# A change to a kernel

A Trainium2 kernel in raw Bass. Each change is traced through the code before it is run; then its result is given, and at the end why.

## The inputs

From the reference program:

~~~python
kernel_name = 'mk_gnn_preln_d4_gnn_r16_704b61'
~~~

The reference program's inputs, by name, type and shape:

~~~text
x: float32 [512, 512]
src: int32 [16384]
dst: int32 [16384]
edge_type_2: int32 [16384]
edge_weight: float32 [16384]
node_vec1: float32 [512, 1]
L0_gnn_W_gcn: float32 [2, 512, 512]
L0_gnn_b_gcn: float32 [2, 512]
L0_gnn_W_mlp: float32 [2, 512, 512]
L0_gnn_b_mlp: float32 [2, 512]
L1_gnn_f_w1: float32 [64, 16]
L1_gnn_f_b1: float32 [16]
L1_gnn_f_w2: float32 [16, 16]
L1_gnn_f_b2: float32 [16]
L1_gnn_s1_w: float32 [4, 16, 512]
L1_gnn_s1_b: float32 [4, 512]
L1_gnn_b1_w: float32 [4, 16, 512]
L1_gnn_b1_b: float32 [4, 512]
L1_gnn_wq: float32 [4, 512, 512]
L1_gnn_bq: float32 [4, 512]
L1_gnn_wk: float32 [4, 512, 512]
L1_gnn_bk: float32 [4, 512]
L1_gnn_wv: float32 [4, 512, 512]
L1_gnn_bv: float32 [4, 512]
L1_gnn_wo: float32 [4, 512, 512]
L1_gnn_bo: float32 [4, 512]
L1_gnn_s2_w: float32 [4, 16, 512]
L1_gnn_s2_b: float32 [4, 512]
L1_gnn_b2_w: float32 [4, 16, 512]
L1_gnn_b2_b: float32 [4, 512]
L1_gnn_m_w1: float32 [4, 512, 512]
L1_gnn_m_b1: float32 [4, 512]
L1_gnn_m_w2: float32 [4, 512, 512]
L1_gnn_m_b2: float32 [4, 512]
L2_gnn_W: float32 [512, 512]
L2_gnn_b: float32 [512]
L2_gnn_diffusion_weights: float32 [4]
L3_gnn_basis1: float32 [30, 512, 512]
L3_gnn_att1: float32 [2, 30]
L3_gnn_gate_w1: float32 [2, 512, 1]
L3_gnn_root1: float32 [512, 512]
L3_gnn_bias1: float32 [512]
L3_gnn_basis2: float32 [30, 512, 512]
L3_gnn_att2: float32 [2, 30]
L3_gnn_gate_w2: float32 [2, 512, 1]
L3_gnn_root2: float32 [512, 512]
L3_gnn_bias2: float32 [512]
~~~

## The kernel

This version passes the check below. Parts that the changes do not touch are left out, as marked.

~~~python
from contextlib import ExitStack
import concourse.bass as bass
from concourse import mybir
ALU = mybir.AluOpType
ACT = mybir.ActivationFunctionType
AX = mybir.AxisListType
F32 = mybir.dt.float32
F32R = mybir.dt.float32r
I32 = mybir.dt.int32
I16 = mybir.dt.int16
U8 = mybir.dt.uint8
P = 128
NODES = 512
D = 512
NT = NODES // P
# ... lines 16 to 23 stand in the diff
FREQS = 32
# ... lines 25 to 30 stand in the diff
SCALE = DH ** -0.5
# ... lines 32 to 34 left out
class Tiles:
    def __init__(self, names, base, banks=RING):
        self.at = {n: j for j, n in enumerate(names)}
        self.base, self.n, self.banks = base, len(names), banks
        self.end = base + len(names)
    def bank(self, name):
        return self.at[name] % self.banks
def l1_order():
# ... lines 43 to 52 left out
    o += [("o", 0)] + ln("b", 0) + [("o", 1)] + ln("b", 1) + [("Tb", 0), ("o", 2)] + ln("b", 2)
# ... lines 54 to 67 stand in the diff
        order1 = l1_order()
        n1 = Tiles(order1, cnt.end)
        assert n1.n % RING == 0
        PER = n1.n
        n2 = Tiles([("T", t) for t in range(4)] + [("A", k, t) for k in range(STEPS + 1) for t in range(4)],
# ... lines 73 to 83 left out
        hi2, e = highs([n for n in n2.at if n[0] == "T" or n[1] < STEPS], HI1 + BLOCKS * PERH)
# ... lines 85 to 91 stand in the diff
        sel = sb("sel", [P, 7, P], F32R)
        stk = sb("stk", [P, NODES], F32R)
# ... lines 94 to 112 left out
        gwh = sb("gwh", [P, 2, KT, 2], F32R)
# ... lines 114 to 119 stand in the diff
        cg = ExitStack()
        craw = sb("craw", [P, 2, D], ctx=cg)
        cond = sb("cond", [P, 4, D], F32R, ctx=cg)
        braw = sb("braw", [P, D], ctx=cg)
        brow = sb("brow", [P, D], F32R, ctx=cg)
# ... lines 125 to 130 stand in the diff
        efl = sb("efl", [P, 3, P], ctx=ec2)
        srcT = sb("srcT", [P, ET], ctx=ec2)
# ... lines 133 to 146 stand in the diff
        rnd = sb("rnd", [2 * FREQS, NODES], ctx=ec2)
# ... lines 148 to 156 left out
        An_l = sb("An_l", [P, NT, NODES], F32R, ctx=ec)
# ... lines 158 to 164 stand in the diff
        diag = sb("diag", [P, NT, P], ctx=ec)
# ... lines 166 to 177 left out
        oT_h = sb("oT_h", [P, HEADS, NODES], F32R, ctx=c1)
# ... lines 179 to 185 stand in the diff
        cg.close()
# ... lines 187 to 195 left out
        c3 = ExitStack()
        Z_h = sb("Z_h", [P, 2, NT, D], F32R, ctx=c3)
        Z_l = sb("Z_l", [P, 2, NT, D], F32R, ctx=c3)
        C_h = sb("C_h", [P, 2, NT, NODES], F32R, ctx=c3)
        C_l = sb("C_l", [P, 2, NT, NODES], F32R, ctx=c3)
# ... lines 201 to 203 left out
        y3 = sb("y3", [P, NT, D], ctx=c3y)
# ... lines 205 to 213 stand in the diff
        small_loaded = sem("small_loaded")
        x_loaded = sem("x_loaded")
        edges_loaded = sem("edges_loaded")
        tile_ready = sem("tile_ready")
        tile_taken = sem("tile_taken")
# ... lines 219 to 232 stand in the diff
        deg_step = sem("deg_step")
# ... lines 234 to 237 left out
        weight_loaded = [sem(f"weight_loaded{s}") for s in range(2)]
        weight_hi = sem("weight_hi")
        weight_lo = sem("weight_lo")
# ... lines 241 to 254 left out
        braw_loaded = sem("braw_loaded")
        brow_hi = sem("brow_hi")
        brow_ready = sem("brow_ready")
# ... lines 258 to 262 left out
        c_hi = sem("c_hi")
        c_ready = sem("c_ready")
# ... lines 265 to 268 left out
        def rows(ap):
            return ap.rearrange("(t p) n -> p t n", p=P)
        W1 = 4
        W2 = W1 + 6 * BLOCKS
        W3 = W2 + 1
        slot = lambda w: (w + 2) % 3
        def last_use(w):
            if w < W1:
                return n0.base + n0.at[(("U", "H")[w % 2], w // 2, 3)]
            if w < W2:
                i, j = divmod(w - W1, 6)
                return n1.base + i * PER + n1.at[(("v", "q", "k", "o", "M", "X")[j], 3)]
            if w == W2:
# ... lines 282 to 299 stand in the diff
                sp.dma_start(dst, src, allow_slow_non_contiguous=True).then_inc(small_loaded, 16)
# ... lines 301 to 317 left out
            def load_cond(b, n, ready):
                if ready is not None:
                    sp.wait_ge(cond_ready, ready)
                for k in range(2):
                    w_, b_ = l1[("s", "b")[k] + f"{n + 1}_w"], l1[("s", "b")[k] + f"{n + 1}_b"]
                    for g in range(3):
                        sp.dma_start(craw[32 * g:32 * g + COND, k, :],
                                     w_[bass.ds(b, 1)].rearrange("a c d -> (a c) d")).then_inc(cond_loaded, 16)
                    sp.dma_start(craw[96:98, k, :], b_[bass.ds(b, 1)].broadcast_to([2, D])).then_inc(cond_loaded, 16)
# ... lines 327 to 382 stand in the diff
            sp.wait_ge(out_stored, 16 * NT)
        @block.gpsimd
        def _(pool):
            g = nc.gpsimd
            for clear in (bias_raw, fw2, cb, craw, braw, ones, half, zero_l, minus_low, minus_loww, ident, quarter):
                v = clear[:].bitcast(F32) if clear is zero_l else clear[:]
                last = g.memset(v, 1.0 if clear is ones else -0.5 if clear is half else 0.0)
# ... lines 390 to 404 left out
            g.affine_select(out=ident[:], in_=ident[:], compare_op=ALU.not_equal, fill=1.0, base=0,
                            pattern=[[-1, P]], channel_multiplier=1)
# ... lines 407 to 412 stand in the diff
            g.iota(freq[FREQS:2 * FREQS, :], [[0, 1]], base=1, channel_multiplier=1, allow_small_or_imprecise_dtypes=True
# ... lines 414 to 445 left out
            for w in range(W3 + 3, W3 + 6):
                low_weight(w, slot(w), w % 2)
# ... lines 448 to 460 stand in the diff
                act.wait_ge(tile_ready, base + (T.at[name] + 1))
                src = bank(T, name)
# ... lines 463 to 468 stand in the diff
            a.activation(whiT[:], ring[:, pre.bank("tab"), 3 * P:4 * P], ACT.Copy).then_inc(whi_ready, 1)
            act.wait_ge(tile_taken, pre.base + pre.at["z1"] + 1)
# ... lines 471 to 480 stand in the diff
            for m in range(NT):
                act.wait_ge(deg_step, 7 + m)
                a.activation(An_h[:, m, :], Araw[:, m, :], ACT.Copy).then_inc(deg_act, 1)
            for l in range(2):
# ... lines 485 to 491 left out
                for t in range(NT):
# ... lines 493 to 496 left out
                    if l == 0:
                        act.wait_ge(leaky_ready, t + 1)
                        a.activation(hb_h[1][:, t, :], hv[:, t % 2, :], ACT.Copy).then_inc(hi_ready, 1)
# ... lines 500 to 511 stand in the diff
                    for j in range(NT):
                        act.wait_ge(tile_taken, after(("s", h, j)))
# ... lines 514 to 538 left out
                hwi(6, after(("o", NT - 1)))
# ... lines 540 to 545 stand in the diff
            for t in range(NT):
                high(n2, n2.base, ("A", 0, t), cur_h[:, 0, t, :])
            hw(W3 + 2)
            for k in range(1, STEPS):
# ... lines 550 to 557 stand in the diff
                act.wait_ge(tile_ready, n3.base + n3.at[("g", l)] + 1)
                a.activation(ge[:], ring[:, n3.bank(("g", l)), 0:2 * NT], ACT.Exp, scale=-1.0).then_inc(gate_exp, 1)
                act.wait_ge(gate_step, l + 1)
                for r in range(2):
                    for t in range(NT):
                        high(n3, n3.base, ("Z", l, r, t), Z_h[:, r, t, :], ACT.Identity,
                             scale=gate[:, 2 * t + r:2 * t + r + 1])
# ... lines 565 to 571 left out
        def _(dve):
            v = nc.vector
            def f(ap):
                return ap.bitcast(F32)
            def bank(T, name):
                return ring[:, T.bank(name), :]
            def ready(T, base, name):
                dve.wait_ge(tile_ready, base + (T.at[name] + 1))
            def taken(T, base, name):
                dve.wait_ge(tile_taken, base + (T.at[name] + 1))
# ... lines 582 to 610 left out
            dve.wait_ge(sel_step, 3)
# ... lines 612 to 617 stand in the diff
            dve.wait_ge(sel_step, 6)
            v.scalar_tensor_tensor(bias_rows[:], f(bias_rows[:]), minus_odd[:], bias_raw[:], ALU.mult, ALU.add).then_inc(sel_step, 1)
# ... lines 620 to 626 left out
            v.tensor_tensor(noise[:], noise[:], rnd[:], ALU.subtract).then_inc(emb_step, 1)
            dve.wait_ge(whi_ready, 1)
# ... lines 629 to 637 stand in the diff
            v.tensor_scalar(sil[0][:], sil[0][:], 1.0, None, ALU.add).then_inc(emb_step, 1)
# ... lines 639 to 643 left out
            v.tensor_scalar(xn_c := macc[:, 0, 0:NODES], bank(pre, "z2"), cb[:], None, ALU.add).then_inc(tile_taken, 1)
# ... lines 645 to 648 left out
            def split_cond(n, count):
# ... lines 650 to 652 left out
                v.scalar_tensor_tensor(cond[:, 2 * n:2 * n + 2, :], f(cond[:, 2 * n:2 * n + 2, :]), minus_loww[:], craw[:],
                                       ALU.mult, ALU.add).then_inc(cond_ready, 1)
# ... lines 655 to 710 stand in the diff
            for t in range(NT):
# ... lines 712 to 730 left out
            for m in range(NT):
                dve.wait_ge(deg_act, m + 1)
                v.tensor_tensor(An_l[:, m, :], Araw[:, m, :], f(An_h[:, m, :]), ALU.subtract).then_inc(deg_step, 1)
            for l in range(2):
# ... lines 735 to 742 stand in the diff
                    dve.wait_ge(leaky_ready, 4 * l + t + 1)
                    if l == 0:
                        dve.wait_ge(hi_ready, hi0[("H", 0, t)] + 1)
# ... lines 746 to 751 stand in the diff
                ins.then_inc(cnt_step, 1)
                return step[0]
            for j in range(NT):
# ... lines 755 to 773 left out
                counted(v.reciprocal(rinv[:, j:j + 1], rowsum[:, 0, j:j + 1]))
# ... lines 775 to 780 stand in the diff
            for t in range(NT):
                norm_stats(x[:, t, :], t, NT + t)
            for t in range(NT):
                normalise(xl[:, t, :], x[:, t, :], t, NT + t)
# ... lines 785 to 790 stand in the diff
# ... lines 791 to 794 left out
                        dve.wait_ge(tile_taken, b + (n1.at[("X", t)] + 1 - PER))
# ... lines 796 to 819 left out
                def probs(h, j):
# ... lines 821 to 824 left out
                    v.tensor_scalar(yp[:, j, :], yp[:, j, :], rden[:, j:j + 1], hasedge[:, j:j + 1], ALU.mult,
                                    ALU.mult).then_inc(probs_ready, 1)
                def attend(h):
# ... lines 828 to 833 stand in the diff
# ... lines 834 to 841 left out
                v.scalar_tensor_tensor(brow[:], f(brow[:]), minus_odd[:], braw[:], ALU.mult, ALU.add).then_inc(brow_ready, 1)
                value(0)
# ... lines 844 to 866 stand in the diff
# ... lines 867 to 871 left out
# ... lines 872 to 878 stand in the diff
            for t in range(NT):
                v.tensor_tensor(x[:, t, :], x[:, t, :], xl[:, t, :], ALU.add).then_inc(l2_step, 1)
# ... lines 881 to 896 left out
            for k in range(1, STEPS + 1):
                for t in range(NT):
# ... lines 899 to 904 left out
                    ins = v.scalar_tensor_tensor(acc2[:, t, :], bank(n2, name), rdw[:, k - 1, t:t + 1], acc2[:, t, :], ALU.mult, ALU.add)
# ... lines 906 to 922 left out
            for t in range(NT):
                c = slice(t * P, (t + 1) * P)
# ... lines 925 to 931 stand in the diff
                taken(n3, n3.base, ("g", l))
# ... lines 933 to 947 left out
        def _(pe):
            te = nc.tensor
# ... lines 950 to 956 left out
            def taken(T, base, name):
                pe.wait_ge(tile_taken, base + (T.at[name] + 1))
            def multiply(out, pairs):
                for n, (l, r) in enumerate(pairs):
                    last = te.matmul(out, l, r, start=n == 0, stop=n == len(pairs) - 1)
# ... lines 962 to 964 left out
            def cols(ap, k, m):
# ... lines 966 to 970 left out
            def transposes(out, ins):
                for n, ap in enumerate(ins):
                    last = te.transpose(out[:, n * P:(n + 1) * P], ap, ident[:])
# ... lines 974 to 976 left out
# ... lines 977 to 1007 stand in the diff
            pe.wait_ge(pass_dve, NT)
            out = begin(mid, mid.base, "deg")
            for j in range(NT):
                last = multiply(out[:, 2 * j:2 * j + 2], [(cols(Araw, m, j), ones[:, 0:2]) for m in range(NT)])
# ... lines 1012 to 1014 left out
            for j in range(NT):
                last = te.matmul(out[:, j * P:(j + 1) * P], ones[:], diag[:, j, :], start=True, stop=True)
# ... lines 1017 to 1147 left out
            for l in range(2):
# ... lines 1149 to 1166 left out
                for m in range(NT):
# ... lines 1168 to 1172 left out
                    else:
                        pairs = [bias_to_rows(6, bias_rows)]
                        pairs += [p for k in range(KT) for p in three(cols(h, k, m), cols(hl, k, m), wrh[:, k, :], wrl[:, k, :])]
                        pairs += [p for r in range(2) for t in range(NT) for p in
                                  three(C_h[:, r, t, m * P:(m + 1) * P], C_l[:, r, t, m * P:(m + 1) * P], Z_h[:, r, t, :], Z_l[:, r, t, :])]
# ... lines 1178 to 1183 stand in the diff
_L2 = ["W", "b", "diffusion_weights"]
# ... lines 1185 to 1187 left out
def kernel(**inputs):
# ... lines 1189 to 1194 left out
    for name in _INS:
        a = _np.ascontiguousarray(inputs[name])
        arrays[f"in_{name}"] = a
# ... lines 1198 to 1207 stand in the diff
~~~

## The check

Each version is built for the chip and then run in the instruction-level simulator with its race detector on. The run must end, and the outputs must be finite and agree with the reference within bounds. A version can fail by a data race, a semaphore race, a deadlock, NaN or inf, wrong values, a read of memory that it has not written, or a refusal by the build. The simulator fills memory that was never written with NaN and refuses most reads of bytes that still belong to an earlier tile.

## Change 1, to the kernel above

~~~diff
--- before.py
+++ after.py
@@ -16,8 +16,9 @@
 KT = D // P
 EDGES = 16384
 ET = EDGES // P
-GRP = 2
-NG = ET // GRP
+BODY = 8
+TURNS = ET // BODY
+SLOTS = 4
 HEADS = 4
 DH = D // HEADS
 BLOCKS = 4
@@ -25,6 +26,7 @@
 PERIOD = 16
 COND = 16
 BASES = 30
+BSLOTS = 3
 STEPS = 3
 RING = 7
 EPS = 1e-5
@@ -54,14 +56,14 @@
     o += [("Tb", 1), ("o", 3)] + ln("b", 3) + [("Tb", 2), ("Tb", 3)]
     o += [("M", m) for m in range(KT)] + [("X", t) for t in range(NT)]
     return o
-def program(nc, x_d, src_d, dst_d, type_d, w_d, noise_d, l0, l1, l2, l3, out_d, mix_d):
+def program(nc, x_d, src_d, dst_d, type_d, w_d, noise_d, l0, l1, l2, l3, out_d, mix_d, ct_d):
     top = ExitStack()
     with top:
         def sb(name, shape, dt=F32, ctx=top):
             return ctx.enter_context(nc.sbuf_tensor(name, shape, dt))
         def sem(name):
             return top.enter_context(nc.semaphore(name))
-        pre = Tiles(["tab", "z1", "z2"], 0)
+        pre = Tiles(["tab", "flag", "z1", "z2"], 0)
         mid = Tiles(["deg", "dinv"], pre.end)
         n0 = Tiles([(s, l, t) for l in range(2) for s in ("G", "U", "H") for t in range(4)], mid.end)
         cnt = Tiles([("C", j) for j in range(NT)], n0.end)
@@ -85,7 +87,6 @@
         hi3, e = highs([n for n in n3.at if n[0] in ("T", "Z") or (n[0] == "R" and n[1] == 0)], e)
         x = sb("x", [P, NT, D])
         mask = sb("mask", [P, NT, NODES])
-        CT = [sb(f"CT{r}", [P, NT, NODES], I16) for r in range(2)]
         adj = sb("adj", [P, NT, NODES], U8)
         ident = sb("ident", [P, P])
         ones = sb("ones", [P, P])
@@ -114,6 +115,9 @@
         gwl = sb("gwl", [P, 2, KT, 2], F32R)
         ge = sb("ge", [P, 2 * NT])
         gate = sb("gate", [P, 2 * NT])
+        att = sb("att", [P, 2, 2, BASES])
+        bas = sb("bas", [P, BSLOTS, D])
+        macc = sb("macc", [P, 2, D])
         wraw = [sb(f"wraw{s}", [P, KT, D]) for s in range(2)]
         wh = [sb(f"wh{s}", [P, KT, D], F32R) for s in range(3)]
         wl = [sb(f"wl{s}", [P, KT, D], F32R) for s in range(3)]
@@ -125,6 +129,7 @@
         ec = ExitStack()
         Araw = sb("Araw", [P, NT, NODES], ctx=ec)
         Csum = sb("Csum", [P, NT, NODES], ctx=ec)
+        CT = [sb(f"CT{r}", [P, NT, NODES], I16, ctx=ec) for r in range(2)]
         ec2 = ExitStack()
         eint = sb("eint", [P, 3, P], I32, ctx=ec2)
         ewt = sb("ewt", [P, P], ctx=ec2)
@@ -133,14 +138,19 @@
         dstT = sb("dstT", [P, ET], ctx=ec2)
         whiT = sb("whiT", [P, ET], F32R, ctx=ec2)
         wloT = sb("wloT", [P, ET], ctx=ec2)
-        isr = [sb(f"isr{r}", [P, ET], ctx=ec2) for r in range(2)]
+        isr1 = sb("isr1", [P, ET], ctx=ec2)
         iota = sb("iota", [P, NODES], ctx=ec2)
         zero_l = sb("zero_l", [P, P], F32R, ctx=ec2)
-        ohs = sb("ohs", [P, 2, GRP, NODES], F32R, ctx=ec2)
-        ohd = sb("ohd", [P, 2, GRP, 4, P], F32R, ctx=ec2)
-        basis = [sb(f"basis{s}", [P, KT, D], ctx=ec2) for s in range(2)]
-        macc = sb("macc", [P, 2, KT * D], ctx=ec2)
-        att = sb("att", [P, 2, 2, BASES], ctx=ec2)
+        ohs = sb("ohs", [P, SLOTS, NODES], F32R, ctx=ec2)
+        ohd = sb("ohd", [P, SLOTS, 4, P], F32R, ctx=ec2)
+        eblk = sb("eblk", [P, P], I32, ctx=ec2)
+        hit = sb("hit", [P, NT, P], ctx=ec2)
+        tile_hit = sb("tile_hit", [P, NT], ctx=ec2)
+        turn_of = sb("turn_of", [P, 3, TURNS], ctx=ec2)
+        turn_hit = sb("turn_hit", [P, NT, TURNS], ctx=ec2)
+        pow2 = sb("pow2", [P, NT, TURNS], ctx=ec2)
+        bits_f = sb("bits_f", [P, NT], ctx=ec2)
+        turn_bits = sb("turn_bits", [P, NT], I32, ctx=ec2)
         bias_raw = sb("bias_raw", [P, D], ctx=ec2)
         selv = sb("selv", [P, 2, 7, P], ctx=ec2)
         noise = sb("noise", [2 * FREQS, NODES], ctx=ec2)
@@ -158,7 +168,7 @@
         hb_h = [sb(f"hb_h{i}", [P, NT, D], F32R, ctx=ec) for i in range(2)]
         hb_l = [sb(f"hb_l{i}", [P, NT, D], F32R, ctx=ec) for i in range(2)]
         D2 = sb("D2", [P, NODES], ctx=ec)
-        xn0 = sb("xn0", [P, NT, D], ctx=ec)
+        xn0 = mask
         slope = sb("slope", [P, 2, D], ctx=ec)
         hv = sb("hv", [P, 2, D], ctx=ec)
         dg = sb("dg", [P, 4, NT], ctx=ec)
@@ -179,7 +189,7 @@
         oT_l = sb("oT_l", [P, HEADS, NODES], F32R, ctx=c1)
         c1.close()
         cc = ExitStack()
-        Cskip = sb("Cskip", [P, 2 * NT, NODES], ctx=cc)
+        Cskip = sb("Cskip", [P, 3 * NT, NODES], ctx=cc)
         ctmp = [sb(f"ctmp{i}", [P, NODES], ctx=cc) for i in range(4)]
         rowsum = sb("rowsum", [P, 2, NT], ctx=cc)
         cc.close()
@@ -205,9 +215,10 @@
         c3y.close()
         hT_h.append(sb("hT_h1", [P, KT, NODES], F32R, ctx=c3))
         hT_l.append(sb("hT_l1", [P, KT, NODES], F32R, ctx=c3))
+        Cr = [sb(f"Cr{r}", [P, NT, NODES], I16, ctx=c3) for r in range(2)]
         c3.close()
         ring = top.enter_context(nc.psum_tensor("ring", [P, RING, 512], F32))
-        edge_ps = [ring[:, 4, :], ring[:, 5, :], ring[:, 6, :]]
+        edge_ps = [[ring[:, 4 - 3 * (m % 2) + j, :] for j in range(3)] for m in range(NT)]
         const_ready = sem("const_ready")
         const_step = sem("const_step")
         sel_step = sem("sel_step")
@@ -219,14 +230,19 @@
         hi_ready = sem("hi_ready")
         table_ready = sem("table_ready")
         whi_ready = sem("whi_ready")
+        flags_ready = sem("flags_ready")
+        dst_ready = sem("dst_ready")
         onehot_ready = sem("onehot_ready")
+        scaled_ready = sem("scaled_ready")
         onehot_used = sem("onehot_used")
         pass_ready = sem("pass_ready")
         pass_act = sem("pass_act")
         pass_dve = sem("pass_dve")
-        basis_loaded = [sem(f"basis_loaded{s}") for s in range(2)]
+        ct_stored = sem("ct_stored")
+        ct_loaded = sem("ct_loaded")
+        basis_loaded = [sem(f"basis_loaded{s}") for s in range(BSLOTS)]
         basis_used = sem("basis_used")
-        mixed = sem("mixed")
+        mix_clear = sem("mix_clear")
         mix_stored = sem("mix_stored")
         emb_step = sem("emb_step")
         emb_act = sem("emb_act")
@@ -282,18 +298,25 @@
                 return n2.base + n2.at[("A", 0, 3)]
             l, j = divmod(w - W3, 3)
             return n3.base + n3.at[("Z", l, j, 3) if j < 2 else ("R", l, 3)]
+        def block_weight(i, j):
+            return l1[("wv", "wq", "wk", "wo", "m_w1", "m_w2")[j]][bass.ds(i, 1)].rearrange("a (t p) n -> p (a t) n", p=P)
+        def weight_source(w):
+            if w < W1:
+                return rows(l0[("W_gcn", "W_mlp")[w % 2]][w // 2])
+            if w < W2:
+                return block_weight(*divmod(w - W1, 6))
+            if w == W2:
+                return rows(l2["W"])
+            l, j = divmod(w - W3, 3)
+            return mix_d[l, j].rearrange("p (k n) -> p k n", k=KT) if j < 2 else rows(l3["root"][l])
+        scales = [None, isr1[:], wloT[:], whiT[:].bitcast(F32)]
+        scaled_by_act = lambda u: 4 - u % 2
         @block.sync
         def _(sp):
             for t, d in enumerate((src_d, dst_d, type_d)):
                 sp.dma_start(eint[:, t, :], d.rearrange("(t p) -> t p", p=P)).then_inc(edges_loaded, 16)
             sp.dma_start(ewt[:], w_d.rearrange("(t p) -> t p", p=P)).then_inc(edges_loaded, 16)
             sp.dma_start(x[:], rows(x_d)).then_inc(x_loaded, 16)
-            def load_weight(w, src, even):
-                if not (isinstance(w, int) and w < 2):
-                    sp.wait_ge(weight_lo, w - 1)
-                sp.dma_start(wraw[even][:], rows(src)).then_inc(weight_loaded[even], 16)
-            load_weight(0, l0["W_gcn"][0], 0)
-            load_weight(1, l0["W_mlp"][0], 1)
             sp.wait_ge(const_ready, 1)
             n_small = [0]
             def small(dst, src):
@@ -327,56 +350,54 @@
             sp.wait_ge(cond_clear, 1)
             load_cond(0, 0, None)
             load_cond(0, 1, 1)
-            for l in range(2):
-                src = l3["basis"][l]
-                with sp.Fori(0, BASES // 2) as q:
-                    for s in range(2):
-                        sp.wait_ge(basis_used, q * 2 + (BASES * l + s + 1))
-                        sp.dma_start(basis[s][:], src[bass.ds(q * 2 + s, 1)].rearrange("a (t p) n -> p (a t) n", p=P)
-                                     ).then_inc(basis_loaded[s], 16)
-                sp.wait_ge(mixed, 2 * l + 2)
-                for r in range(2):
-                    sp.dma_start(mix_d[l, r], macc[:, r, :]).then_inc(mix_stored, 16)
-            load_weight(2, l0["W_gcn"][1], 0)
-            load_weight(3, l0["W_mlp"][1], 1)
-            load_weight(W1, l1["wv"][0], 0)
-            load_weight(W1 + 1, l1["wq"][0], 1)
-            def block_loads(i, nxt, nxt_v, nxt_q):
-                sp.wait_ge(brow_ready, i)
+            def bases(c, g):
+                l, k = (c // KT, c % KT) if isinstance(c, int) else (1, c - KT)
+                for s in range(BSLOTS):
+                    sp.wait_ge(basis_used, c * BASES + (g * BSLOTS + (s + 1)))
+                    src = l3["basis"][l][bass.ds(g * BSLOTS + s, 1), bass.ds(k * P, P), :]
+                    sp.dma_start(bas[:, s, :], src.rearrange("a k n -> (a k) n")).then_inc(basis_loaded[s], 16)
+            def store_mix(c):
+                l, k = (c // KT, c % KT) if isinstance(c, int) else (1, c - KT)
+                sp.wait_ge(basis_used, c * BASES + (BASES + BSLOTS))
+                sp.dma_start(mix_d[l].rearrange("r p n -> p r n")[:, :, bass.ds(k * D, D)], macc[:]).then_inc(mix_stored, 16)
+            GROUPS = BASES // BSLOTS
+            bases(0, 0)
+            for c in range(KT):
+                with sp.Fori(1, GROUPS) as g:
+                    bases(c, g)
+                bases(c + 1, 0)
+                store_mix(c)
+                if c == 1:
+                    sp.wait_ge(pass_act, 2 * NT)
+                    sp.wait_ge(pass_dve, NT)
+                    for r in range(2):
+                        sp.dma_start(ct_d[r], CT[r][:]).then_inc(ct_stored, 16)
+            def load_biases(i):
                 for j, name in enumerate(("bv", "bq", "bk", "bo", "m_b1", "m_b2")):
                     sp.dma_start(braw[2 * j:2 * j + 2, :], l1[name][bass.ds(i, 1)].broadcast_to([2, D])
                                  ).then_inc(braw_loaded, 16)
-                w = lambda name: l1[name][bass.ds(i, 1)].rearrange("a k n -> (a k) n")
-                load_weight(i * 6 + (W1 + 2), w("wk"), 0)
-                load_weight(i * 6 + (W1 + 3), w("wo"), 1)
-                load_weight(i * 6 + (W1 + 4), w("m_w1"), 0)
-                load_weight(i * 6 + (W1 + 5), w("m_w2"), 1)
+            def block_loads(i, nxt, last):
+                c = i + KT
                 load_cond(nxt, 0, i * 2 + 2)
-                load_weight(i * 6 + (W1 + 6), nxt_v, 0)
+                with sp.Fori(1, EARLY // 2) as g:
+                    bases(c, g)
+                sp.wait_ge(brow_ready, i + 1)
+                load_biases(nxt)
+                with sp.Fori(EARLY // 2, EARLY) as g:
+                    bases(c, g)
                 load_cond(nxt, 1, i * 2 + 3)
-                load_weight(i * 6 + (W1 + 7), nxt_q, 1)
+                with sp.Fori(EARLY, GROUPS) as g:
+                    bases(c, g)
+                if not last:
+                    bases(c + 1, 0)
+                store_mix(c)
+            load_biases(0)
             with sp.Fori(0, BLOCKS - 1) as i:
-                nx = lambda name: l1[name][bass.ds(i + 1, 1)].rearrange("a k n -> (a k) n")
-                block_loads(i, i + 1, nx("wv"), nx("wq"))
-            sp.wait_ge(mix_stored, 64)
-            mixw = lambda l, r: mix_d[l, r].rearrange("p (k n) -> p k n", k=KT)
-            wsrc = []
-            for l in range(2):
-                wsrc += [mixw(l, 0), mixw(l, 1), rows(l3["root"][l])]
-            def load_last(w, src):
-                sp.wait_ge(weight_lo, w - 1)
-                sp.dma_start(wraw[w % 2][:], src).then_inc(weight_loaded[w % 2], 16)
-            i = BLOCKS - 1
-            sp.wait_ge(brow_ready, i)
-            for j, name in enumerate(("bv", "bq", "bk", "bo", "m_b1", "m_b2")):
-                sp.dma_start(braw[2 * j:2 * j + 2, :], l1[name][i:i + 1].broadcast_to([2, D])).then_inc(braw_loaded, 16)
-            for j, name in enumerate(("wk", "wo", "m_w1", "m_w2")):
-                load_last(i * 6 + W1 + 2 + j, rows(l1[name][i]))
-            load_cond(i, 0, i * 2 + 2)
-            load_last(W2, rows(l2["W"]))
-            load_cond(i, 1, i * 2 + 3)
-            for j in range(6):
-                load_last(W3 + j, wsrc[j])
+                block_loads(i, i + 1, False)
+            block_loads(BLOCKS - 1, BLOCKS - 1, True)
+            sp.wait_ge(tile_taken, n2.base)
+            for r in range(2):
+                sp.dma_start(Cr[r][:], ct_d[r]).then_inc(ct_loaded, 16)
             for t in range(NT):
                 sp.wait_ge(tile_taken, n3.base + n3.at[("R", 1, t)] + 1)
                 sp.dma_start(out_d[t * P:(t + 1) * P, :], x[:, t, :]).then_inc(out_stored, 16)
@@ -407,6 +428,9 @@
             g.iota(iota[:], [[1, NODES]], base=0, channel_multiplier=0, allow_small_or_imprecise_dtypes=True)
             g.iota(selv[:, 0, :, :], [[-2, 7], [0, P]], base=0, channel_multiplier=1, allow_small_or_imprecise_dtypes=True)
             g.iota(rowno[:], [[0, 1]], base=0, channel_multiplier=1)
+            g.iota(turn_of[:, 0, :], [[-BODY, TURNS]], base=0, channel_multiplier=1, allow_small_or_imprecise_dtypes=True)
+            for q in range(TURNS):
+                g.memset(pow2[:, :, q], float(2 ** q))
             g.iota(freq[0:FREQS, :], [[0, 1]], base=1, channel_multiplier=1, allow_small_or_imprecise_dtypes=True
                    ).then_inc(const_step, 1)
             pool.wait_ge(const_step, 5)
@@ -448,13 +472,20 @@
         @block.scalar
         def _(act):
             a = nc.scalar
-            def high_weight(w, s, r, half_w, freed):
+            def high_weight(w, s, r, half_w, freed, following):
+                if following is not None:
+                    if not (isinstance(w, int) and w == 0):
+                        act.wait_ge(weight_lo, w)
+                    act.dma_start(wraw[1 - r][:], following).then_inc(weight_loaded[1 - r], 16)
                 act.wait_ge(weight_loaded[r], half_w * 16 + 16)
                 if freed is not None:
                     act.wait_ge(tile_ready, freed)
                 a.activation(wh[s][:], wraw[r][:], ACT.Copy).then_inc(weight_hi, 1)
             def hw(w):
-                high_weight(w, slot(w), w % 2, w // 2, last_use(w - 3) + 1 if w >= 3 else None)
+                if w + 1 == W3 or w + 1 == W3 + 3:
+                    act.wait_ge(mix_stored, 16 * KT * (1 if w + 1 == W3 else 2))
+                high_weight(w, slot(w), w % 2, w // 2, last_use(w - 3) + 1 if w >= 3 else None,
+                            weight_source(w + 1) if w + 1 < W3 + 6 else None)
             def bank(T, name):
                 return ring[:, T.bank(name), :]
             def high(T, base, name, out, func=ACT.Copy, **kw):
@@ -463,6 +494,7 @@
                 if len(out.shape) == 3:
                     src = src.rearrange("p (a b) -> p a b", a=out.shape[1])
                 a.activation(out, src, func, **kw).then_inc(hi_ready, 1)
+            act.dma_start(wraw[0][:], weight_source(0)).then_inc(weight_loaded[0], 16)
             act.wait_ge(emb_step, 4)
             a.activation(rnd[:], noise[:], ACT.Sin, scale=TURN).then_inc(emb_act, 1)
             act.wait_ge(tile_ready, pre.base + pre.at["tab"] + 1)
@@ -471,10 +503,24 @@
             a.activation(sil[0][:], sil[1][:], ACT.Exp, scale=-1.0).then_inc(emb_act, 1)
             hw(0)
             hw(1)
+            act.wait_ge(flags_ready, 1)
             for m in range(NT):
+                bits = act.value_load(turn_bits[0:1, m:m + 1], min_val=0, max_val=2 ** TURNS - 1)
+                with act.Fori(0, TURNS) as q:
+                    with act.If(((bits >> q) & 1) > 0):
+                        for u in range(BODY):
+                            n = q * BODY + (m * ET + u)
+                            act.wait_ge(dst_ready, n + 1)
+                            s, e = u % SLOTS, bass.ds(q * BODY + u, 1)
+                            for r in range(1, scaled_by_act(u)):
+                                last = a.activation(ohd[:, s, r, :], ohd[:, s, 0, :].bitcast(F32), ACT.Copy,
+                                                    scale=scales[r][:, e])
+                            last.then_inc(scaled_ready, 1)
+                    with act.Else():
+                        act.drain().then_inc(scaled_ready, BODY)
                 act.wait_ge(pass_ready, m + 1)
-                a.activation(CT[0][:, m, :], edge_ps[1], ACT.Copy).then_inc(pass_act, 1)
-                a.activation(Araw[:, m, :], edge_ps[0], ACT.Copy).then_inc(pass_act, 1)
+                a.activation(CT[1][:, m, :], edge_ps[m][2], ACT.Copy).then_inc(pass_act, 1)
+                a.activation(Araw[:, m, :], edge_ps[m][0], ACT.Copy).then_inc(pass_act, 1)
             for t in range(NT):
                 act.wait_ge(ln_xn, t + 1)
                 a.activation(hb_h[0][:, t, :], xn0[:, t, :], ACT.Relu).then_inc(h0_hi, 1)
@@ -500,12 +546,16 @@
             for j in range(NT):
                 act.wait_ge(cnt_step, CNT * j + 2)
                 a.activation(ctmp[3][:], ctmp[1][:], ACT.Ln).then_inc(cnt_act, 1)
-            with act.Fori(0, BLOCKS) as i:
+            def block_highs(i, last):
                 b = i * PER + n1.base
                 def hi(name, out, func=ACT.Copy):
                     high(n1, b, name, out, func)
                 def hwi(j, freed):
-                    high_weight(None, j % 3, j % 2, i * 3 + (W1 // 2 + j // 2), freed)
+                    if last:
+                        hw(W1 + 6 * i + j)
+                    else:
+                        high_weight(i * 6 + (W1 + j), j % 3, j % 2, i * 3 + (W1 // 2 + j // 2), freed,
+                                    block_weight(i + (j + 1) // 6, (j + 1) % 6))
                 def after(name):
                     return b + (n1.at[name] + 1)
                 def exps(h):
@@ -540,6 +590,9 @@
                 for m in range(KT):
                     hi(("M", m), vm_h[:, m, :], ACT.Relu)
                 hwi(7, after(("M", KT - 1)))
+            with act.Fori(0, BLOCKS - 1) as i:
+                block_highs(i, False)
+            block_highs(BLOCKS - 1, True)
             hw(W3 + 1)
             for t in range(NT):
                 high(n2, n2.base, ("T", t), y2T_h[:, :, t * P:(t + 1) * P])
@@ -550,8 +603,9 @@
                 for t in range(NT):
                     high(n2, n2.base, ("A", k, t), cur_h[:, k % 2, t, :], ACT.Identity, scale=rinv[:, t:t + 1])
             act.wait_ge(y_ready, 2 * NT)
+            act.wait_ge(ct_loaded, 32)
             for r in range(2):
-                a.activation(C_h[:, r, :, :], CT[r][:], ACT.Copy).then_inc(c_hi, 1)
+                a.activation(C_h[:, r, :, :], Cr[r][:], ACT.Copy).then_inc(c_hi, 1)
             for t in range(NT):
                 high(n3, n3.base, ("T", t), hT_h[0][:, :, t * P:(t + 1) * P])
             for l in range(2):
@@ -612,6 +666,19 @@
             v.tensor_scalar(minus_odd[:], rowno[:], -1.0, None, ALU.mult).then_inc(sel_step, 1)
             dve.wait_ge(edges_loaded, 64)
             v.tensor_copy(efl[:], eint[:]).then_inc(table_ready, 1)
+            v.tensor_scalar(eblk[:], eint[:, 1, :], P.bit_length() - 1, None, ALU.arith_shift_right).then_inc(table_ready, 1)
+            v.tensor_scalar(turn_of[:, 1, :], turn_of[:, 0, :], 0.0, None, ALU.is_ge).then_inc(table_ready, 1)
+            dve.wait_ge(table_ready, 3)
+            for m in range(NT):
+                last = v.tensor_scalar(hit[:, m, :], eblk[:], float(m), None, ALU.is_equal)
+            last.then_inc(table_ready, 1)
+            v.scalar_tensor_tensor(turn_of[:, 2, :], turn_of[:, 0, :], BODY - 1.0, turn_of[:, 1, :], ALU.is_le, ALU.mult
+                                   ).then_inc(table_ready, 1)
+            dve.wait_ge(table_ready, 5)
+            v.reduce_max(tile_hit[:], hit[:], AX.X).then_inc(table_ready, 1)
+            dve.wait_ge(table_ready, 6)
+            v.tensor_tensor(turn_hit[:], tile_hit[:].unsqueeze(2).broadcast_to([P, NT, TURNS]),
+                            turn_of[:, 2, :].unsqueeze(1).broadcast_to([P, NT, TURNS]), ALU.mult).then_inc(table_ready, 1)
             dve.wait_ge(small_loaded, 16 * SMALL)
             v.tensor_copy(bias_rows[:], bias_raw[:]).then_inc(sel_step, 1)
             v.tensor_copy(gwh[:], gw[:]).then_inc(sel_step, 1)
@@ -629,9 +696,15 @@
             tab = bank(pre, "tab")
             v.tensor_copy(srcT[:], tab[:, 0:P])
             v.tensor_copy(dstT[:], tab[:, P:2 * P])
-            v.tensor_scalar(isr[0][:], tab[:, 2 * P:3 * P], 0.0, None, ALU.is_equal)
-            v.tensor_scalar(isr[1][:], tab[:, 2 * P:3 * P], 0.0, None, ALU.not_equal).then_inc(table_ready, 1)
+            v.tensor_scalar(isr1[:], tab[:, 2 * P:3 * P], 0.0, None, ALU.not_equal).then_inc(table_ready, 1)
             v.tensor_tensor(wloT[:], tab[:, 3 * P:4 * P], f(whiT[:]), ALU.subtract).then_inc(tile_taken, 1)
+            ready(pre, pre.base, "flag")
+            v.scalar_tensor_tensor(turn_hit[:].rearrange("p m q -> p (m q)"), bank(pre, "flag")[:, 0:NT * TURNS], 1.0,
+                                   pow2[:].rearrange("p m q -> p (m q)"), ALU.min, ALU.mult).then_inc(tile_taken, 1)
+            taken(pre, pre.base, "flag")
+            v.reduce_sum(bits_f[:], turn_hit[:], AX.X).then_inc(table_ready, 1)
+            dve.wait_ge(table_ready, 9)
+            v.tensor_copy(turn_bits[:], bits_f[:]).then_inc(flags_ready, 1)
             ready(pre, pre.base, "z1")
             v.tensor_scalar(sil[1][:], bank(pre, "z1")[0:COND, :], fb1[:], None, ALU.add).then_inc(tile_taken, 1)
             dve.wait_ge(emb_act, 2)
@@ -655,56 +728,62 @@
             split_cond(0, 0)
             split_cond(1, 1)
             dve.wait_ge(emb_step, 9)
-            v.memset(macc[:], 0.0).then_inc(mixed, 1)
-            v.engine_nop().then_inc(basis_used, 2)
-            dve.wait_ge(mixed, 1)
-            dve.wait_ge(table_ready, 2)
+            v.engine_nop().then_inc(basis_used, BSLOTS)
+            def clear_mix(c):
+                if not (isinstance(c, int) and c == 0):
+                    dve.wait_ge(mix_stored, c * 16)
+                v.memset(macc[:], 0.0).then_inc(mix_clear, 1)
+            def mix_at(c, g, s):
+                n = c * BASES + g * BSLOTS + s
+                l = c // KT if isinstance(c, int) else 1
+                dve.wait_ge(basis_loaded[s], c * (16 * BASES // BSLOTS) + (g * 16 + 16))
+                if isinstance(g, int) and g == 0 and s == 0:
+                    dve.wait_ge(mix_clear, c + 1)
+                dve.wait_ge(basis_used, n + BSLOTS)
+                e = bass.ds(g * BSLOTS + s, 1)
+                for r in range(2):
+                    last = v.scalar_tensor_tensor(macc[:, r, :], bas[:, s, :], att[:, l, r, e], macc[:, r, :], ALU.mult, ALU.add)
+                last.then_inc(basis_used, 1)
+            def turn(m, q, bits):
+                with dve.If(((bits >> q) & 1) > 0):
+                    for u in range(BODY):
+                        n = q * BODY + (m * ET + u)
+                        s, e = u % SLOTS, bass.ds(q * BODY + u, 1)
+                        dve.wait_ge(onehot_used, n + 1)
+                        cols = iota[:, m * P:(m + 1) * P]
+                        v.tensor_scalar(ohd[:, s, 0, :], cols, dstT[:, e], None, ALU.is_equal).then_inc(dst_ready, 1)
+                        for r in range(scaled_by_act(u), 4):
+                            v.tensor_scalar(ohd[:, s, r, :], cols, dstT[:, e], scales[r][:, e], ALU.is_equal, ALU.mult)
+                        v.tensor_scalar(ohs[:, s, :], iota[:], srcT[:, e], None, ALU.is_equal).then_inc(onehot_ready, 1)
+                with dve.Else():
+                    dve.drain().then_inc(dst_ready, BODY)
+                    dve.drain().then_inc(onehot_ready, BODY)
+            dve.wait_ge(flags_ready, 1)
+            dve.wait_ge(table_ready, 9)
             dve.wait_ge(tile_taken, pre.base + 1)
-            BODY = 8
-            TURNS = ET // GRP // BODY
-            def onehots(m, q, u):
-                n = q * BODY + u
-                dve.wait_ge(onehot_used, n + (m * (ET // GRP) + 1))
-                for k in range(GRP):
-                    e = bass.ds(n * GRP + k, 1)
-                    s = u % 2
-                    v.tensor_scalar(ohs[:, s, k, :], iota[:], srcT[:, e], None, ALU.is_equal)
-                    cols = iota[:, m * P:(m + 1) * P]
-                    for r, val in enumerate((f(whiT[:, e]), wloT[:, e], isr[0][:, e], isr[1][:, e])):
-                        last = v.tensor_scalar(ohd[:, s, k, r, :], cols, dstT[:, e], val, ALU.is_equal, ALU.mult)
-                last.then_inc(onehot_ready, 1)
-            def mix(l, first, q, s, r):
-                b = q * 2 + (first + s)
-                if r == 0:
-                    dve.wait_ge(basis_loaded[s], q * 16 + (BASES * l + first) // 2 * 16 + 16)
-                dve.wait_ge(basis_used, b + (BASES * l + 2))
-                ins = v.scalar_tensor_tensor(macc[:, r, :], basis[s][:].rearrange("p a b -> p (a b)"), att[:, l, r, bass.ds(b, 1)],
-                                             macc[:, r, :], ALU.mult, ALU.add)
-                if r == 1:
-                    ins.then_inc(basis_used, 1)
-            def turn(m, q, with_mix):
-                for u in range(BODY):
-                    onehots(m, q, u)
-                    if with_mix and u % 2:
-                        mix(m // 2, (m % 2) * 2 * TURNS, q, u // 4, (u // 2) % 2)
+            MT = BASES // 2
             for m in range(NT):
-                bases = min(BASES - (m % 2) * 2 * TURNS, 2 * TURNS)
-                with dve.Fori(0, bases // 2) as q:
-                    turn(m, q, True)
-                for q in range(bases // 2, TURNS):
-                    turn(m, q, False)
+                if m % 2 == 0:
+                    clear_mix(m // 2)
+                    dve.wait_ge(mix_clear, m // 2 + 1)
+                bits = dve.value_load(turn_bits[0:1, m:m + 1], min_val=0, max_val=2 ** TURNS - 1)
+                with dve.Fori(0, MT // BSLOTS) as g:
+                    for s in range(BSLOTS):
+                        mix_at(m // 2, g + (m % 2) * (MT // BSLOTS), s)
+                        turn(m, g * BSLOTS + s, bits)
+                for q in range(MT, TURNS):
+                    turn(m, q, bits)
                 dve.wait_ge(pass_ready, m + 1)
-                v.tensor_copy(CT[1][:, m, :], edge_ps[2])
+                v.tensor_copy(Csum[:, m, :], edge_ps[m][1])
                 dve.wait_ge(pass_act, 2 * m + 1)
-                v.tensor_tensor(Csum[:, m, :], edge_ps[2], CT[0][:, m, :], ALU.add).then_inc(pass_dve, 1)
-                if m % 2:
-                    l = m // 2
-                    dve.wait_ge(basis_used, BASES * (l + 1) + 2)
-                    v.engine_nop().then_inc(mixed, 1)
-                    dve.wait_ge(mix_stored, 32 * (l + 1))
-                    if l == 0:
-                        v.memset(macc[:], 0.0).then_inc(mixed, 1)
-                        dve.wait_ge(mixed, 3)
+                v.tensor_tensor(CT[0][:, m, :], edge_ps[m][1], CT[1][:, m, :], ALU.subtract).then_inc(pass_dve, 1)
+            mixes = [(c, g, s) for c in (2, 3) for g in range(BASES // BSLOTS) for s in range(BSLOTS)]
+            def mix_some(count):
+                for c, g, s in mixes[:count]:
+                    if g == s == 0:
+                        clear_mix(c)
+                    mix_at(c, g, s)
+                del mixes[:count]
             dve.wait_ge(x_loaded, 16)
             for t in range(NT):
                 norm_stats(x[:, t, :], t, t)
@@ -735,8 +814,10 @@
                 gb, ub = 1 - l, l
                 for m in range(KT):
                     low(n0, n0.base, ("G", l, m), hi0[("G", l, m)], hb_l[gb][:, m, :], hb_h[gb][:, m, :])
+                    mix_some(2)
                 for m in range(KT):
                     low(n0, n0.base, ("U", l, m), hi0[("U", l, m)], hb_l[ub][:, m, :], hb_h[ub][:, m, :])
+                    mix_some(2)
                 for t in range(NT):
                     dve.wait_ge(slope_ready, 4 * l + t + 1)
                     v.tensor_tensor(hv[:, t % 2, :], bank(n0, ("H", l, t)), slope[:, t % 2, :], ALU.max).then_inc(leaky_ready, 1)
@@ -746,6 +827,7 @@
                         v.tensor_tensor(hb_l[1][:, t, :], hv[:, t % 2, :], f(hb_h[1][:, t, :]), ALU.subtract).then_inc(tile_taken, 1)
                     else:
                         v.tensor_tensor(x[:, t, :], x[:, t, :], hv[:, t % 2, :], ALU.add).then_inc(tile_taken, 1)
+                    mix_some(2)
             step = [0]
             def counted(ins):
                 step[0] += 1
@@ -775,6 +857,8 @@
                 dve.wait_ge(cnt_act, j + 1)
                 counted(v.scalar_tensor_tensor(mask[:, j, :], ctmp[3][:], 1.0 / SCALE, ctmp[0][:], ALU.mult, ALU.add))
                 assert step[0] == CNT * (j + 1)
+                mix_some(3)
+            assert not mixes
             dve.wait_ge(cnt_step, CNT * NT)
             for k in range(STEPS):
                 v.tensor_scalar(rdw[:, k, :], rinv[:], dw[:, k + 1:k + 2], None, ALU.mult).then_inc(l2_step, 1)
@@ -785,6 +869,7 @@
                 dve.wait_ge(ln_xn, NT + t + 1)
                 v.tensor_scalar(xl[:, t, :], xl[:, t, :], 0.0, None, ALU.max).then_inc(xl_ready, 1)
             dve.wait_ge(xl_ready, NT)
+            dve.wait_ge(ct_stored, 32)
             with dve.Fori(0, BLOCKS) as i:
                 b = i * PER + n1.base
                 hb = i * PERH + HI1
@@ -828,6 +913,12 @@
                     for m in range(NT):
                         lo(("PT", h, m), PT_l[:, m, :], PT_h[:, m, :])
                     lo(("PV", h), oT_l[:, h, :], oT_h[:, h, :])
+                order = [(g, s) for g in range(BASES // BSLOTS) for s in range(BSLOTS)]
+                def mix_some(count):
+                    for g, s in order[:count]:
+                        mix_at(i + KT, g, s)
+                    del order[:count]
+                clear_mix(i + KT)
                 stats_of("a", 0)
                 stats_of("a", 1)
                 conditioned("a", 0)
@@ -844,23 +935,31 @@
                 transposed("a", 1)
                 conditioned("a", 3)
                 value(1)
+                mix_some(1)
                 transposed("a", 2)
                 value(2)
+                mix_some(1)
                 transposed("a", 3)
                 value(3)
+                mix_some(2)
                 for h in range(HEADS):
                     lo(("q", h), qk_l[:, 0, :], qk_h[:, 0, :])
+                    mix_some(1)
                     if h:
                         probs(h - 1, NT - 1)
                     lo(("k", h), qk_l[:, 1, :], qk_h[:, 1, :])
+                    mix_some(2)
                     if h:
                         attend(h - 1)
+                        mix_some(2)
                     masked(h, 0)
                     for j in range(1, NT):
                         masked(h, j)
                         probs(h, j - 1)
                 probs(HEADS - 1, NT - 1)
                 attend(HEADS - 1)
+                mix_some(2)
+                assert len(order) == (BASES // BSLOTS - EARLY) * BSLOTS
                 for t in range(NT):
                     residual("o", t)
                     taken(n1, b, ("o", t))
@@ -872,7 +971,9 @@
                 split_cond(0, i * 2 + 2)
                 for m in range(KT):
                     lo(("M", m), vm_l[:, m, :], vm_h[:, m, :], func=ALU.max, scalar=0.0)
+                    mix_some(1)
                 split_cond(1, i * 2 + 3)
+                mix_some(2)
                 for t in range(NT):
                     residual("X", t)
             dve.wait_ge(tile_taken, n2.base)
@@ -925,7 +1026,7 @@
                 low(n3, n3.base, ("T", t), hi3[("T", t)], hT_l[0][:, :, c], hT_h[0][:, :, c])
             for r in range(2):
                 dve.wait_ge(c_hi, r + 1)
-                v.tensor_tensor(C_l[:, r, :, :], CT[r][:], f(C_h[:, r, :, :]), ALU.subtract).then_inc(c_ready, 1)
+                v.tensor_tensor(C_l[:, r, :, :], Cr[r][:], f(C_h[:, r, :, :]), ALU.subtract).then_inc(c_ready, 1)
             for l in range(2):
                 dve.wait_ge(gate_exp, l + 1)
                 v.tensor_scalar(gate[:], ge[:], 1.0, None, ALU.add).then_inc(tile_taken, 1)
@@ -977,31 +1078,42 @@
             pe.wait_ge(table_ready, 1)
             out = ring[:, pre.bank("tab"), :]
             transposes(out, [efl[:, 0, :], efl[:, 1, :], efl[:, 2, :], ewt[:]]).then_inc(tile_ready, 1)
+            pe.wait_ge(table_ready, 7)
+            te.matmul(ring[:, pre.bank("flag"), 0:NT * TURNS], ones[:], turn_hit[:].rearrange("p m q -> p (m q)"),
+                      start=True, stop=True).then_inc(tile_ready, 1)
             pe.wait_ge(small_loaded, 16 * SMALL)
             pe.wait_ge(emb_act, 1)
             te.matmul(ring[0:COND, pre.bank("z1"), :], fw1[:], rnd[:], start=True, stop=True).then_inc(tile_ready, 1)
             pe.wait_ge(emb_step, 7)
             te.matmul(ring[:, pre.bank("z2"), :], fw2[:], sil[0][:], start=True, stop=True).then_inc(tile_ready, 1)
             zeros = zero_l[:].unsqueeze(1).broadcast_to([P, NODES // P, P])
-            BODY = 8
-            TURNS = ET // GRP // BODY
+            pe.wait_ge(flags_ready, 1)
             for m in range(NT):
-                if m:
-                    pe.wait_ge(pass_act, 2 * m)
-                    pe.wait_ge(pass_dve, m)
-                for n, ps in enumerate(edge_ps):
+                if m == 1:
+                    pe.wait_ge(tile_taken, pre.end)
+                if m >= 2:
+                    pe.wait_ge(pass_act, 2 * m - 2)
+                    pe.wait_ge(pass_dve, m - 1)
+                bits = pe.value_load(turn_bits[0:1, m:m + 1], min_val=0, max_val=2 ** TURNS - 1)
+                ps_w, ps_c, ps_c1 = edge_ps[m]
+                for ps in edge_ps[m]:
                     last = te.matmul(ps, zero_l[:], zeros, start=True, stop=False)
                 if m == 0:
-                    last.then_inc(onehot_used, 2)
+                    last.then_inc(onehot_used, SLOTS)
                 with pe.Fori(0, TURNS) as q:
-                    for u in range(BODY):
-                        pe.wait_ge(onehot_ready, q * BODY + (m * (ET // GRP) + u + 1))
-                        for k in range(GRP):
-                            s = u % 2
-                            for r, ps in enumerate((edge_ps[0], edge_ps[0], edge_ps[1], edge_ps[2])):
-                                last = te.matmul(ps, ohd[:, s, k, r, :], ohs[:, s, k, :], start=False, stop=False)
-                        last.then_inc(onehot_used, 1)
-                for ps in edge_ps:
+                    with pe.If(((bits >> q) & 1) > 0):
+                        for u in range(BODY):
+                            n = q * BODY + (m * ET + u)
+                            s = u % SLOTS
+                            pe.wait_ge(onehot_ready, n + 1)
+                            te.matmul(ps_c, ohd[:, s, 0, :], ohs[:, s, :], start=False, stop=False)
+                            pe.wait_ge(scaled_ready, n + 1)
+                            for r, ps in ((1, ps_c1), (2, ps_w), (3, ps_w)):
+                                last = te.matmul(ps, ohd[:, s, r, :], ohs[:, s, :], start=False, stop=False)
+                            last.then_inc(onehot_used, 1)
+                    with pe.Else():
+                        pe.drain().then_inc(onehot_used, BODY)
+                for ps in edge_ps[m]:
                     last = te.matmul(ps, zero_l[:], zeros, start=False, stop=True)
                 last.then_inc(pass_ready, 1)
             pe.wait_ge(pass_act, 2 * NT)
@@ -1178,6 +1290,7 @@
                     multiply(begin(n3, B, ("R", l, m)), pairs).then_inc(tile_ready, 1)
 SMALL = 8 + 7 + 1 + 2 + 6 + 1
 CNT = 10
+EARLY = 8
 _L0 = ["W_gcn", "b_gcn", "W_mlp", "b_mlp"]
 _L1 = ["f_w1", "f_b1", "f_w2", "f_b2", "s1_w", "s1_b", "b1_w", "b1_b", "wq", "bq", "wk", "bk", "wv", "bv", "wo", "bo",
        "s2_w", "s2_b", "b2_w", "b2_b", "m_w1", "m_b1", "m_w2", "m_b2"]
@@ -1198,10 +1311,11 @@
         d[name] = nc.dram_tensor(f"in_{name}", a.shape, _mybir.dt.from_np(a.dtype), kind="ExternalInput").ap()
     out = nc.dram_tensor("out", (NODES, D), _mybir.dt.float32, kind="ExternalOutput").ap()
     mix_d = nc.dram_tensor("mix_scratch", (2, 2, P, KT * D), _mybir.dt.float32).ap()
+    ct_d = nc.dram_tensor("count_scratch", (2, P, NT, NODES), _mybir.dt.int16).ap()
     l0 = {n: d[f"L0_gnn_{n}"] for n in _L0}
     l1 = {n: d[f"L1_gnn_{n}"] for n in _L1}
     l2 = {"W": d["L2_gnn_W"], "b": d["L2_gnn_b"], "dw": d["L2_gnn_diffusion_weights"]}
     l3 = {n: [d[f"L3_gnn_{n}{l}"] for l in (1, 2)] for n in ("basis", "att", "gate_w", "root", "bias")}
-    program(nc, d["x"], d["src"], d["dst"], d["edge_type_2"], d["edge_weight"], d["node_vec1"], l0, l1, l2, l3, out, mix_d)
+    program(nc, d["x"], d["src"], d["dst"], d["edge_type_2"], d["edge_weight"], d["node_vec1"], l0, l1, l2, l3, out, mix_d, ct_d)
     r = _run(nc, [arrays], core_ids=[0])
     return r.results[0]["out"]
~~~

### Trace

1. Hunks in order.
- Constants: GRP/NG go; BODY=8, TURNS=16, SLOTS=4, BSLOTS=3.
- `pre` gains tile "flag"; CT moves into `ec`; att, bas and a 4 KiB macc go to the top level.
- ec2: one-hot slots reshaped, turn-flag buffers added, basis removed.
- `xn0 = mask`; Cskip grows to 3*NT rows; `Cr` added in c3; edge_ps alternates banks 4-6 and 1-3.
- New semaphores: flags_ready, dst_ready, scaled_ready, ct_stored, ct_loaded, mix_clear.
- SP: base loads by 128-row chunk, counts spilled to ct_d, biases loaded one block ahead.
- ACT: issues the weight DMAs and scales the one-hots.
- Pool: turn_of and pow2. DVE: flags, conditional turns, mixes spread over the phases. PE: flag matmul, conditional turns. EARLY=8; ct_d scratch in DRAM.

2. Flags. table_ready runs: efl 1, eblk 2, turn_of 3, hit 4, range product 5, reduce_max 6, turn_hit 7, isr1 8, reduce_sum 9. PE waits 7 before `te.matmul(ring[:, pre.bank("flag"), 0:NT * TURNS]`; DVE waits 9 before turn_bits. Values: dst>>7 is the block; turn_of is p-8q kept in 0..7; the ones matmul sums 128 partitions; min 1 times 2^q gives at most 65535, exact in fp32. The second input pow2 is in SBUF, so only one input is PSUM. DVE's constants wait is in left-out lines, but pow2 and turn_of precede the freq iota that carries the increment.

3. One-hot slots. onehot_used starts at 4. For n=0 DVE waits 1; for n=4 it waits 5, so edge 0 has been used; n=511 waits 512, so edge 507 has been used. u%4 equals n%4 because BODY is 8. ACT writes r=1..3 for even u and r=1,2 for odd u; DVE writes r=3 for odd u. PE waits onehot_ready and scaled_ready at n+1, then releases the slot.
Can a skipped turn desynchronise? Each Else adds BODY to that engine's own semaphore after a drain, and every engine reads the same bits. With q=0 taken and q=1 skipped, n=16 waits for 17, which needs PE past q=0 and its drain (value 20). Counts close.

4. PSUM in the passes. Pass 0 uses banks 4-6, pass 1 banks 1-3. Pass 1 waits `pe.wait_ge(tile_taken, pre.end)`=4, so flag, z1 and z2 (banks 1,2,3) are released. Pass 2 waits pass_act 2 and pass_dve 1, the release of pass 0. ACT reads edge_ps[m][2] and [0], DVE reads [1]: different banks, as the Trainium skill's PSUM page demands. CT[0] is total minus CT[1], and DVE waits pass_act 2m+1 for CT[1].

5. Base ring. bases(c,g) waits c*30+g*3+s+1; the use count starts at 3, so base n waits for base n-3 to be consumed. mix_at waits basis_loaded[s] at 160c+16g+16, one load in flight per semaphore. For c=0 the last use gives 33, which store_mix(0) awaits; clear_mix(1) awaits mix_stored 16. Trips: m=0 and m=1 take 15 bases each; the L0 and count phases take 48+12=60, for chunks 2 and 3. A block takes 4+12+6+2=24, leaving 6, matching the assert, then 4+2. All balanced.

6. Can SP and DVE lock in a block? SP holds at bases(c,1) until DVE consumes base 0, which follows brow. brow needs biases for block i, loaded by load_biases(0) or the previous block_loads. load_cond(nxt,1,2i+3) needs split_cond(0), which comes before the last six mixes. No cycle.

7. Weights on ACT. hw(w) waits weight_lo w before loading w+1 into the other wraw, so w-1 has been split. hw(W2) waits mix_stored 64 before reading mix_d[0]; hw(W3+2) waits 128. Slot: (4+6i+j+2)%3 = j%3. The last block routes through hw(W1+18+j), so hwi(6) is W2. These close.

8. CT and Cr. Cskip is now 24 KiB, covering Araw 8, Csum 8 and the two CT of 4 each, so ctmp does not fall on CT. DVE waits ct_stored 32 before the blocks. SP's Cr load waits tile_taken n2.base, which DVE raises only after that wait, so the DRAM read follows the store. ACT waits ct_loaded 32. Whether Cr clears the L2 buffers depends on left-out allocations. xn0 on mask: mask is written only in the count phase, after L0 has used xn0.

9. Bias loads, counted. The old code made BLOCKS=4 loads, each after `sp.wait_ge(brow_ready, i)`. The new code makes load_biases(0), then one per block_loads after `sp.wait_ge(brow_ready, i + 1)`: i=0,1,2 load blocks 1,2,3, and `block_loads(BLOCKS - 1, BLOCKS - 1, True)` loads block 3 again. That is five loads, 30 DMAs, braw_loaded 480. DVE's block loop runs four times with one brow split each, raising brow_ready to 4; four trips use 384. Who waits for the fifth? The conditions also reload block 3 in the last block, but split_cond(0/1, i*2+2/3) consumes them there. For bases, `if not last:` suppresses the surplus load. For biases no printed wait covers 480, and the left-out lines are unchanged from code whose total was 384.

10. Do those bytes get reused? braw is in cg, 12 KiB above cg's base (craw 4, cond 8). `cg.close()` comes before the later stage tensors, and those are larger: Z_h alone is 16 KiB. So the L2 or L3 buffers at that place cover braw's rows 0..11, and ACT or DVE writes them.
Does anything else order the fifth load before those writes? Later SP loads (bases g=4..9, Cr) are awaited, but the Trainium skill's DMA page says completion is not FIFO per issuing engine and only the full increment shows that data landed. SP's wait on brow_ready 4 orders the DMA after brow's read, not before the later overwrite. In simulated time the DMA lands long before, so values would survive, but no wait on `braw_loaded` orders the two writes.

11. Weighing. Flags, slots, base counts and weight order close. The surplus bias load into braw, whose storage is handed on after cg closes, is likely unordered with the later writers. It is the only fault found. The doubt is whether the detector counts order through later awaited DMAs of the same queue, and where exactly the left-out buffers lie. The forecast is a data race over braw's bytes.

Verdict before the run: it fails with a data race (chance of passing: 42 in 100).

### Result

The version failed with a semaphore race.

~~~text
SemaphoreRace: The program ends on core 0 but no engine of the core is ordered after these semaphore increments. Wait for each on core 0 before the program ends (a plain Pool drain also waits for Pool's own DMAs):
  semaphore $152 braw_loaded: SP (I-615) (incremented it to 400), SP (I-616) (incremented it to 416), SP (I-617) (incremented it to 432), 2 more, and last SP (I-620) (incremented it to 480)
~~~

## Trying a fix

Step 9 found it: the six unawaited `braw_loaded` increments, 400 to 480 (SP I-615 to I-620, two of them folded into "2 more"), are the surplus `load_biases(nxt)` in the last block. The repair is to drop that load, keeping the four consumed ones that total 384.

~~~diff
--- before.py
+++ after.py
@@ -383,5 +383,6 @@
                     bases(c, g)
                 sp.wait_ge(brow_ready, i + 1)
-                load_biases(nxt)
+                if not last:
+                    load_biases(nxt)
                 with sp.Fori(EARLY // 2, EARLY) as g:
                     bases(c, g)
~~~

Block 0's biases come from `load_biases(0)` and blocks 1 to 3 from the loop, so `braw_loaded` ends at 384, which the fourth bias split takes. The wait on `brow_ready` stays and is met by that split. The surplus write to storage handed on after `cg` also disappears. No space changes. The message names no other semaphore; the remaining risk is wrong values that this report hid in left-out lines. Chance of passing: 84 in 100.

The patched version passed the check.

The run confirms that dropping the fifth load leaves no unawaited `braw_loaded` increment. The patched version was not run on a chip. The patch cures the fault and gives up nothing of the change. In the last block `sp.wait_ge(brow_ready, i + 1)` stays, though no bias load follows it there, and SP's base loads from `EARLY // 2` on are still held by it. That the fourth split waits for 384 rests on left-out lines.

## Why change 1 failed

The kernel before the change met it by loading biases once per block, a load for each split.

The trace in hindsight. Step 9 had the right totals and "no printed wait covers 480". Step 10 then turned to bytes, and step 11 chose a data race on `braw`. Besides an overlap, the race needed that nothing orders the load before later work, and step 11 left as a doubt whether later awaited DMAs of the same queue do. The remark that the DMA lands "long before" in simulated time is unproved.

The semaphore needed no overlap. The surplus increments and an end that waits on `out_stored` were printed, and step 9 had argued that the left-out lines wait for no more than 384, so that count should have ranked first. Step 9 even noted that `if not last:` guards the surplus base load but not the biases; the patched version puts the same guard on them.

To carry over. When a load is moved one trip ahead of its use, count loads against consumers through the last trip, and check that some engine is ordered after every load's increment before the program ends. A DMA increment that no engine is ordered after is a fault in this check even when nobody reads the data.
